# A change to a kernel

A Trainium2 kernel in raw Bass. Each change is traced through the code before it is run; then its result is given, and at the end why.

## The inputs

From the reference program:

~~~python
kernel_name = 'mk_prb_d1_jaxref_r8_c63ea5'
~~~

The reference program's inputs, by name, type and shape:

~~~text
L0_attn_x: float32 [4, 1024, 128]
L0_attn_W_attn: float32 [128, 384]
L0_attn_b_attn: float32 [384]
L0_attn_W_proj: float32 [128, 128]
L0_attn_b_proj: float32 [128]
L0_attn_score_gain: float32 []
L0_ffn_gate_w: float32 [128, 8]
L0_ffn_gate_b: float32 [8]
L0_ffn_w1: float32 [8, 128, 256]
L0_ffn_b1: float32 [8, 256]
L0_ffn_w2: float32 [8, 128, 256]
L0_ffn_b2: float32 [8, 256]
L0_ffn_wg: float32 [8, 256, 256]
L0_ffn_bg: float32 [8, 256]
L0_ffn_w3: float32 [8, 256, 128]
L0_ffn_b3: float32 [8, 128]
~~~

## The kernel

This version passes the check below. Parts that the changes do not touch are left out, as marked.

~~~python
from contextlib import ExitStack
import concourse.bass as bass
from concourse import mybir
F32 = mybir.dt.float32
BF16 = mybir.dt.bfloat16
I32 = mybir.dt.int32
ALU = mybir.AluOpType
ACT = mybir.ActivationFunctionType
AX = mybir.AxisListType.X
P = 128
LN_EPS = 1e-5
SMALL = 1e-6
HUGE = 1e30
TINY = 1e-37
HALF = 512
TERMS = ((0, 3, 0), (3, 5, 1), (5, 6, 2))
NK = 6
VW = 10
SUM_R, SUM_U = 8, 9
def wait(engine, semaphore, value):
    if isinstance(value, int) and value <= 0:
        return
    engine.wait_ge(semaphore, value)
def layer_kernel(nc, x, w_attn, b_attn, w_proj, b_proj, score_gain, gate_w, gate_b, w_expert, out):
    B, T, C = x.shape
    E, _, WW = w_expert.shape
    F = 2 * P
    H = 16
    D = C // H
    N = B * T
    NT = N // P
    TB = T // P
    assert C == P and D == 8 and F == 2 * P
    TOPK = 2
    R = 2 * P
# ... lines 36 to 40 left out
    NQ = B * H // 4
    CH = T // HALF
    STEPS = [(c, j) for c in range(CH) for j in range(TB) if P * j < HALF * (c + 1)]
    NS = len(STEPS)
    LOW = [max(0, P * j - HALF * c) for c, j in STEPS]
# ... lines 46 to 74 left out
    PIECE_AT, PIECE_COUNT = [[] for _ in range(ALL)], [{"V": 0, "A": 0}]
# ... lines 76 to 85 left out
    NU, AVLAG = 4, 2
    NXT, NWB, NYB = 6, 3, 4
# ... lines 88 to 97 left out
    NE = B - 1
# ... lines 99 to 104 left out
    for n in range(ALL):
        takers += [("piece", m) for m, _ in PIECE_AT[n]] + [("score", 4 * n + g) for g in range(2 if NARROW[n % NS] else 4)]
        for kind, i in FFN_AT[n]:
            takers += [("m1", i), ("m2", i)] if kind == "m" else [(kind, i)]
        takers += [("sums", b) for b in side(n, S_TURN)]
        takers += [("proj", CH * b + c) for c in range(CH) for b in side(n, S_PROJ + c)]
# ... lines 111 to 116 stand in the diff
            return ctx.enter_context(nc.sbuf_tensor(name, shape, dt))
        def sem(name):
# ... lines 119 to 125 stand in the diff
        r_d = dram("scales", [NE, H, TB, P])
# ... lines 127 to 132 stand in the diff
        by_tile = sb("same_expert_earlier_tile", [P, 2, NT + 1, E], BF16)
        causal = sb("causal", [P, P])
        usel = sb("usel", [P, VW])
# ... lines 136 to 138 left out
        iota_x = sb("iota_x", [P, NX + 1])
        wa = sb("wa", [P, 3 * C + E])
        wp = sb("wp", [P, C])
# ... lines 142 to 147 stand in the diff
        gain = sb("gain", [P, 1])
        gsign = sb("gsign", [P, 4])
        xn_row = sb("xn_row", [P, NT, XW])
        xn = xn_row[:, :, 0:C]
        xt_all = sb("xt_all", [P, 2 * NXT, XW])
        row_to = [sb(f"row_to{i}", [P, 4], I32) for i in range(2)]
        logit = sb("logit", [P, NT, E])
# ... lines 155 to 160 left out
        def late(name, shape, dt=F32):
            return weights.enter_context(nc.sbuf_tensor(name, shape, dt))
        wb = [late(f"wb{i}", [P, WW]) for i in range(NWB)]
        xT = [late(f"xT{i}", [P, 2, R]) for i in range(2)]
        x1 = [late(f"x1_{i}", [P, 2, R]) for i in range(2)]
        zT = [late(f"zT{i}", [P, 2, 2, R]) for i in range(2)]
        sT = [late(f"sT{i}", [P, 2, 2, R]) for i in range(2)]
# ... lines 168 to 177 stand in the diff
        parts = [weights.enter_context(nc.sbuf_tensor(f"parts{b}", [P, 2, 3, T], BF16)) for b in (0, 2)]
        parts.append(weights.enter_context(nc.sbuf_tensor("parts3", [P, 2, 3, T], BF16)))
        weights.close()
# ... lines 181 to 183 left out
        mrow, sums, fw = sb("mrow", [P, 1, H, TB]), sb("sums", [P, 2, P]), sb("fw", [P, 3, P])
        yT, scale = sb("yT", [P, T]), sb("scale", [P, T])
        sb("rest_of_early", [P, 6 * T + B * T - NT * C - 6 * P - 2 * T - pad])
# ... lines 187 to 205 stand in the diff
        s_ready, u_ready, w_done, w_mask = sem("scores_ready"), sem("u_ready"), sem("w_done"), sem("w_masked")
        r_ready = [sem(f"r_ready{i}") for i in range(NU)]
        used = sem("u_and_r_used")
        acc_ev = sem("acc_evacuated")
        y_out, s_out = [sem("y_stored0"), sem("y_stored1")], [sem("sums_stored0"), sem("sums_stored1")]
        p_ready, p_used = sem("piece_ready"), {"V": sem("piece_used_vec"), "A": sem("piece_used_act")}
        fx = [sem(f"ffn_x_in{i}") for i in range(NXT)]
        fy = [sem(f"ffn_y_out{i}") for i in range(2)]
        mm = {n: sem(f"ffn_{n}_done") for n in ("tx", "m1", "m2", "ga", "gb", "my")}
# ... lines 215 to 218 left out
        sc_out, sc_in = sem("scales_stored"), sem("scales_in")
        y_in, yn_ready, proj = [sem(f"y_in{b}") for b in range(B)], sem("yn_ready"), sem("proj")
        x_again, res_x, res_y = sem("x_in_again"), sem("x_and_bias"), sem("attention_added")
        res_p, res_v = sem("experts_added_pool"), sem("experts_added_vec")
        gathered = [sem(f"gathered{b}") for b in range(B)]
        res_out = sem("result_out")
        phase = ExitStack()
        def tmp(name, shape, dt=F32):
            return phase.enter_context(nc.sbuf_tensor(name, shape, dt))
# ... lines 228 to 233 stand in the diff
        rt.insert(4, None)
        m_b = tmp("m_b", [P, NT, E], BF16)
        n_b = tmp("n_b", [P, 2, P], BF16)
        eq = [tmp(f"eq{i}", [P, E, 8 >> i]) for i in range(4)]
        rs = tmp("rs", [P, 12, NT])
        rx = tmp("rx", [P, NX + 1, E])
        rxs = tmp("rxs", [P, NX + 1])
# ... lines 241 to 250 stand in the diff
        W = [tmp(f"W{i}", [P, 4, HALF]) for i in range(NU)]
        yq = [tmp(f"yq{i}", [P, CH, HALF]) for i in range(2)]
        yb = [tmp(f"yb{i}", [P, 4, C]) for i in range(2)]
        assert 2 * CH * HALF + NYB * 2 * C <= 3 * T
        if 3 * T - 2 * CH * HALF - NYB * 2 * C:
            tmp("rest_of_parts", [P, 3 * T - 2 * CH * HALF - NYB * 2 * C])
        junk = {e: [tmp(f"junk_{e}{i}", [P, HALF], BF16) for i in range(2)] for e in "VA"}
# ... lines 258 to 264 stand in the diff
        flat = [bk[:, :, :].rearrange("p a n -> p (a n)") for bk in bank]
        row = lambda v: v.rearrange("(a n) -> a n", a=1)
# ... lines 267 to 277 stand in the diff
        def score(n, g):
            w = HALF - LOW[n % NS]
            if not NARROW[n % NS]:
# ... lines 281 to 300 left out
        def piece_sums(engine, b, to):
            for e in "VA":
                wait(engine, p_used[e], PIECE_COUNT[NP * 4 * (b + 1)][e])
            wait(engine, ms_t, b)
            by_n = msum[:, :, :, :].rearrange("p (b q) g n -> p n b (q g)", b=B)
            bs = slice(b, b + 1)
            for n in range(TB):
                if n == TB - 1:
                    engine.memset(to[:, :, :, n], 0.0).then_inc(m_row, 1)
                elif TB - 1 + n < MCOLS:
# ... lines 311 to 335 stand in the diff
            for b in range(B):
                wait(sp, x_in[b % 2], b // 2 * 16)
                sp.dma_start(x_t[:, b * TB:(b + 1) * TB, :], x_v[:, b * TB:(b + 1) * TB, :]).then_inc(x_in[b % 2], 16)
            sp.wait_ge(c_pool, 13)
            xs_t = xs_d.rearrange("(i p m) c -> i p m c", p=P, m=2)
            for k in range(NYB):
                tiles = xs_t[k::NYB].rearrange("i p m c -> p i (m c)")
# ... lines 343 to 368 stand in the diff
                    sp.dma_start(s_q[q, k], yq[par][at::32, :, :].rearrange("g c n -> g (c n)")).then_inc(s_out[par], 16)
# ... lines 370 to 388 stand in the diff
                        te[0:1, i:i + 3], engines=[mybir.EngineType.SP],
                        min_val=0, max_val=E - 1, skip_runtime_bounds_check_because="te is a minimum with E - 1")[1]
                if i >= NWB:
# ... lines 392 to 399 left out
            T_AT = [max(SCATTERS // PER_STEP + 1, STEP_OF["tx", i // 2] - 4) for i in range(NX)]
            for n in range(ALL):
                q, at = divmod(n, NS)
# ... lines 403 to 409 stand in the diff
                    if T_AT[i] == n:
                        if i == 0:
# ... lines 412 to 415 left out
                for b in side(n, S_SUMS + 1):
                    for par in range(2):
                        sp.wait_ge(s_out[par], 64 * (b + 1) + par)
# ... lines 419 to 471 left out
        def _(pool):
# ... lines 473 to 497 left out
            pool.tensor_tensor(eq[0][:, :, :], of_e[:, :, 0:8], of_e[:, :, 8:16], ALU.add).then_inc(c_tile, 1)
            for k, w in enumerate((4, 2, 1)):
                pool.wait_ge(c_tile, k + 1)
                pool.tensor_tensor(eq[k + 1][:, :, 0:w], eq[k][:, :, 0:w], eq[k][:, :, w:2 * w], ALU.add).then_inc(c_tile, 1)
            pool.wait_ge(c_tile, 4)
            for k in range(2):
                pool.tensor_copy(by_tile[:, k, :, :], eq[3][:, :, 0].unsqueeze(1).to_broadcast([P, NT + 1, E])).then_inc(c_tile, 1)
            for k in range(2):
# ... lines 506 to 514 stand in the diff
                if t == 0:
                    wait(pool, xs_out, 16 * k * NT)
# ... lines 517 to 522 left out
            def x_and_bias(b):
                pool.wait_ge(x_again, 16)
                pool.wait_ge(w_late, 48)
                some = xr[:, b * TB:(b + 1) * TB, :]
# ... lines 527 to 549 left out
            for n in range(ALL):
# ... lines 551 to 566 left out
                for p in range(2):
                    if by_pool(n, p):
# ... lines 569 to 572 left out
                        some = slot[:, 2 * p:2 * p + 2, 0:w]
# ... lines 574 to 584 left out
        def _(act):
# ... lines 586 to 588 left out
            act.dma_start(bv[:, :], rows_of(row(b_attn[2 * C:3 * C]), C)).then_inc(w_in, 16)
            act.dma_start(wa[:, 3 * C:], gate_w).then_inc(w_in, 16)
            act.dma_start(bgate[:, :], rows_of(row(gate_b), E)).then_inc(w_late, 16)
            act.dma_start(wp[:, :], w_proj).then_inc(w_late, 16)
            act.dma_start(bp[:, :], rows_of(row(b_proj), C)).then_inc(w_late, 16)
            def root(k, tiles):
                act.wait_ge(ln_v, LN_VAR[k])
                act.activation(lnw[:, 1, tiles], lnw[:, 0, tiles], ACT.Sqrt).then_inc(ln_s, 1)
# ... lines 597 to 638 stand in the diff
            def evacuate(kind, k):
                if kind == "tx":
                    n = len(tiles_of(k))
                    act.wait_ge(mm["tx"], k + 1)
                    wait(act, mm["m2"], 2 * k - 2)
                    act.copy(xT[k % 2][:, 0:n, :].rearrange("p m t -> p (m t)"), bank_of("tx", k)[:, 0:n * R]).then_inc(ev["tx"], 1)
                if kind == "m":
                    act.wait_ge(mm["m1"], k + 1)
                    wait(act, ev["m2"], k - 1)
                    for h in range(2):
                        last = act.activation(x1[k % 2][:, h, :], bank_of("m1", k)[:, h * R:(h + 1) * R], ACT.Identity,
                                              bias=wb[k % NWB][:, IN_B1 + h:IN_B1 + h + 1])
                    last.then_inc(ev["m1"], 1)
                if kind in ("ga", "gb"):
                    h = int(kind == "gb")
                    act.wait_ge(mm[kind], k + 1)
                    wait(act, mm["my"], k - 1)
                    for i in tiles_of(k):
                        last = act.activation(sT[k % 2][:, h, i % 2, :], bank_of(kind, k)[:, i % 2 * R:(i % 2 + 1) * R], ACT.Silu,
                                              bias=wb[i % NWB][:, IN_BG + h:IN_BG + h + 1])
                    last.then_inc(ev[kind], 1)
            for n in range(ALL + AVLAG + 2):
                y = n - AVLAG - 1
                if y >= 0 and y % NS in ENDS:
# ... lines 663 to 669 stand in the diff
                    act.copy(yq[q % 2][:, STEPS[y % NS][0], :], acc).then_inc(acc_ev, 1)
                if n < ALL:
                    for m, e in PIECE_AT[n]:
                        if e == "A":
                            act.wait_ge(p_ready, m + 1)
                            k_th, at = PIECE_COUNT[m]["A"], 0
                            wait(act, p_used["A"], k_th - 1)
# ... lines 677 to 692 left out
                for p in range(2):
                    if 0 <= y < ALL and not by_pool(y, p):
# ... lines 695 to 698 left out
                        some = W[y % NU][:, 2 * p:2 * p + 2, 0:HALF - LOW[y % NS]]
                        act.activation(some, some, ACT.Square).then_inc(r_ready[y % NU], 1)
        @block.tensor
        def _(pe):
# ... lines 703 to 774 stand in the diff
                return last
            def ffn(kind, k):
                if kind == "m":
# ... lines 778 to 780 left out
                    for part, at in (("m1", IN_W1), ("m2", IN_W2)):
                        wait_bank(pe, part, k)
# ... lines 783 to 787 left out
                to = bank_of(kind, k)
# ... lines 789 to 794 left out
                for i in tiles_of(k):
                    w, at = wb[i % NWB], i % 2 * R
# ... lines 797 to 804 left out
                    if kind == "my":
                        for m in range(2):
                            cols = slice(at + m * C, at + (m + 1) * C)
                            for h in range(2):
                                last = pe.matmul(to[:, cols], sT[k % 2][:, h, i % 2, m * P:(m + 1) * P],
# ... lines 810 to 821 stand in the diff
                        for g, t, k, w, _ in PIECES[m % NP]:
                            last = pe.matmul(piece(m)[:, at:at + w], QS[par][in_rows[g % 2], g // 2, P * t:P * (t + 1)],
# ... lines 824 to 832 left out
                if n < ALL:
# ... lines 834 to 839 left out
                    for c in range(CH):
                        for b in side(n, S_PROJ + c):
                            pe.wait_ge(yn_ready, b + 1)
                            wait_bank(pe, "proj", CH * b + c)
                            for t in range(TB // CH):
                                at = (c * (TB // CH) + t) * P
# ... lines 846 to 880 left out
                last.then_inc(proj, 1)
        @block.vector
# ... lines 883 to 894 stand in the diff
            def following(instruction):
                in_order[0] += 1
                instruction.then_inc(ln_v, 1)
                vec.wait_ge(ln_v, in_order[0])
            def mean_and_var(b):
                vec.wait_ge(x_in[b % 2], 16 * (b // 2 + 1))
                for t in range(b * TB, (b + 1) * TB):
                    last = vec.bn_stats(st[:, t, :], x_t[:, t, :])
                following(last)
# ... lines 904 to 910 stand in the diff
                vec.wait_ge(ln_s, k + 1)
                following(vec.reciprocal(lnw[:, 2, tiles], lnw[:, 1, tiles]))
                following(vec.tensor_tensor(lnw[:, 3, tiles], lnw[:, 0, tiles], lnw[:, 2, tiles], ALU.mult))
# ... lines 914 to 942 stand in the diff
                instructions[-1].then_inc(route, 1)
                vec.wait_ge(route, steps[0])
# ... lines 945 to 951 stand in the diff
            chain(vec.tensor_reduce(rs[:, 1, :], rt[1][:, :, :], AX, ALU.min))
            chain(vec.tensor_tensor(rt[2][:, :, :], e_of, by_e(rs[:, 1, :]), ALU.is_equal))
# ... lines 954 to 958 left out
            chain(vec.tensor_tensor(rt[5][:, :, :], e_of, by_e(rs[:, 3, :]), ALU.is_equal),
                  vec.tensor_tensor(rs[:, 4, :], rs[:, 2, :], rs[:, 0, :], ALU.subtract))
# ... lines 961 to 969 stand in the diff
            a, k = 0, 1
            for b_ in (1, 2, 3):
# ... lines 972 to 982 left out
            chain(*[vec.tensor_tensor(to, rt[3][:, :, :], chosen[:, :, :], ALU.mult)
                    for to, chosen in ((rt[0][:, :, :], rt[2]), (rt[1][:, :, :], rt[5]))])
# ... lines 985 to 1006 stand in the diff
            vec.tensor_tensor(gsign[:, 3:4], gsign[:, 2:3], gsign[:, 2:3], ALU.mult).then_inc(s_gain, 1)
            vec.wait_ge(s_gain, 5)
            def evacuate(kind, k):
                if kind == "m":
                    vec.wait_ge(mm["m2"], k + 1)
                    vec.wait_ge(ev["m1"], k + 1)
                    wait(vec, mm["gb"], k // 2 - 1)
# ... lines 1014 to 1017 left out
                if kind == "my":
                    vec.wait_ge(mm["my"], k + 1)
                    wait(vec, fy[k % 2], 64 * (k // 2))
                    for i in tiles_of(k):
                        at = slice(i % 2 * 2, i % 2 * 2 + 2)
# ... lines 1023 to 1044 left out
            for n in range(ALL):
                for m, e in PIECE_AT[n]:
                    if e == "V":
                        vec.wait_ge(p_ready, m + 1)
                        k_th, at = PIECE_COUNT[m]["V"], 0
# ... lines 1050 to 1072 left out
                for c in range(CH):
                    for b in side(n, S_PROJ + c):
                        vec.wait_ge(proj, CH * b + c + 1)
                        vec.wait_ge(res_x, b + 1)
                        some = xr[:, b * TB + c * TB // CH:b * TB + (c + 1) * TB // CH, :]
# ... lines 1078 to 1094 left out
            for c in range(CH):
                vec.wait_ge(proj, CH * NE + c + 1)
                some = xr[:, NE * TB + c * TB // CH:NE * TB + (c + 1) * TB // CH, :]
# ... lines 1098 to 1100 left out
def expert_rows(np, w1, b1, w2, b2, wg, bg, w3, b3):
    E, C, F = w1.shape
# ... lines 1103 to 1105 left out
def kernel(**inputs):
# ... lines 1107 to 1112 left out
    for name, a in [(n, inputs[n]) for n in _INS] + [("experts", expert_rows(np, *of_ffn))]:
# ... lines 1114 to 1117 left out
        args.append(nc.dram_tensor("in_" + name, a.shape, mybir.dt.from_np(a.dtype), kind="ExternalInput").ap())
    shape = np.asarray(inputs["L0_attn_x"]).shape
    args.append(nc.dram_tensor("out", shape, F32, kind="ExternalOutput").ap())
# ... lines 1121 to 1123 left out
~~~

## The check

Each version is built for the chip and then run in the instruction-level simulator with its race detector on. The run must end, and the outputs must be finite and agree with the reference within bounds. A version can fail by a data race, a semaphore race, a deadlock, NaN or inf, wrong values, a read of memory that it has not written, or a refusal by the build. The simulator fills memory that was never written with NaN and refuses most reads of bytes that still belong to an earlier tile. The race detector takes semaphore waits and drains, with what follows from them, as order. Queue order serves between TensorE's matmuls and transposes, except in the row-tile case below; on another engine it does not order a compute instruction's write after an earlier compute instruction's read, whatever the distance. It also counts as data races, when nothing orders them, two engines on one PSUM bank and 32-partition quadrant, reads included; two matmuls from different row tiles of one tiling mode into one bank and quadrant; and two Pool instructions in which different Q7 cores both read or both write the same 16 partitions, the cores being counted from each operand's start partition. A wait on an engine's compute instruction covers its earlier compute instructions. Most reads of SBUF or PSUM bytes last written under another tensor's name are refused, padding included.

## Change 1, to the kernel above

~~~diff
--- before.py
+++ after.py
@@ -111,6 +111,14 @@
     PLACE = {who: k for k, who in enumerate(takers)}
     B_POOL = 2
     ROUTE_M, ROUTE_PLACES, ROUTE_STEPS = 12, 24, 27
+    QUAD_LOADS = 2 * (1 + 3 + 2 * 2 + 2) + 1
+    CASTS = [(0, 1, 0), (0, 0, 0), (0, 1, 1), (0, 0, 1), (0, 1, 2), (0, 0, 2), (1, 1, 0), (1, 0, 0), (1, 1, 1), (1, 0, 1),
+             (1, 1, 2), (1, 0, 2)] + [(b, k, p) for b in (2, 3) for p in range(3) for k in (1, 0)]
+    LESS = [who for who in CASTS if who[2] < 2]
+    cast_of = lambda b, k, p: CASTS.index((b, k, p)) + 1
+    less_of = lambda b, k, p: LESS.index((b, k, p)) + 1
+    KQ_AT = {(0, 1): 0, (0, 0): 1, (1, 1): 0, (1, 0): 1, (2, 1): 3, (2, 0): 0, (3, 1): 1, (3, 0): 3}
+    KQ_PRIOR = {(1, 1): (0, 1), (1, 0): (0, 0), (2, 0): (1, 1), (3, 1): (1, 0), (3, 0): (2, 1)}
     ctx = ExitStack()
     with ctx:
         def sb(name, shape, dt=F32):
@@ -119,7 +127,7 @@
             return ctx.enter_context(nc.semaphore(name))
         def dram(name, shape, dt=F32):
             return nc.dram_tensor(name, shape, dt, kind="Internal").ap()
-        qk_d = dram("qk_stacked", [2, B * P, NK, T], BF16)
+        qk_d = dram("qk_parts", [2, B * P, 3, T], BF16)
         v_d = dram("v_stationary", [NQ, P, TB, 4 * VW])
         y_d = dram("attention_of_v", [B * H, D, T])
         s_d = dram("sums_of_r_and_u", [2, B * H, T])
@@ -127,6 +135,8 @@
         xs_d = dram("sorted_x", [NX * R, XW])
         ys_d = dram("weighted_y", [N * TOPK + NYB * R, C])
         ident = sb("ident", [P, P])
+        minus = [sb(f"minus_{n}", [P, P], BF16) for n in "qk"]
+        gneg = sb("gneg", [P, 1])
         ones = sb("ones", [P, P])
         tri = sb("earlier", [P, P], BF16)
         ones_b = sb("ones_b", [P, P], BF16)
@@ -142,6 +152,7 @@
         bq = sb("bq", [P, 1])
         bq_s = sb("bq_s", [P, 1])
         bv = sb("bv", [P, C])
+        wv, bv_q = sb("wv", [P, C + E]), sb("bv_q", [P, C])
         sel = sb("sel", [P, TB, C])
         bgate = sb("bgate", [P, E])
         bp = sb("bp", [P, C])
@@ -168,10 +179,9 @@
         weights.close()
         xr = xn
         x_t = weights.enter_context(nc.sbuf_tensor("x_t", [P, NT, C], F32))
-        qkf = x_t[:, :, :].rearrange("p n c -> p (n c)").rearrange("p (a s t) -> p a s t", a=2, s=2)
         early = weights.enter_context(ExitStack())
         early.enter_context(nc.sbuf_tensor("before_vb", [P, 3 * T], F32))
-        vb = [early.enter_context(nc.sbuf_tensor(f"vb{i}", [P, 4, TB, 4, VW], F32)) for i in range(2)]
+        vb = [early.enter_context(nc.sbuf_tensor(f"vb{i}", [P, 4, TB, VW, 4], F32)) for i in range(2)]
         early.enter_context(nc.sbuf_tensor("behind_vb", [P, 3 * T - 2 * 4 * TB * 4 * VW], F32))
         xnT_all = early.enter_context(nc.sbuf_tensor("xnT_all", [P, B, T], F32))
         early.close()
@@ -187,19 +197,18 @@
         xt = [xt_all[:, 2 * i:2 * i + 2, :] for i in range(NXT)]
         bank = [ctx.enter_context(nc.psum_tensor(f"bank{i}", [P, 2, HALF], F32)) for i in range(4)]
         c_pool, c_vec, c_tile = sem("constants_pool"), sem("constants_vec"), sem("tile_constants")
+        wv_set = sem("v_weights_set")
         w_in, w_ffn = sem("small_weights_in"), [sem(f"expert_in{i}") for i in range(NWB)]
         x_in, w_late = [sem("x_in0"), sem("x_in1")], sem("late_weights_in")
-        xn_ready = sem("xn_ready")
+        xn_ready = [sem(f"xn_ready{b}") for b in range(B)]
         s_gain = sem("gain_sign")
         ln_v, ln_s = sem("ln_vector"), sem("ln_sqrt")
         tr_done, xnT_ready = sem("xn_transposed"), sem("xnT_ready")
         q_mm, k_mm, v_mm = sem("q_mm"), sem("k_mm"), sem("v_mm")
-        qk_f = sem("qk_float_ready")
         v_ev, lg_ev, k_mean, m_mm = sem("v_evacuated"), sem("logits_evacuated"), sem("k_mean"), sem("k_mean_mm")
-        part_a, part_b = sem("part_rounded"), sem("second_part_rounded_vec")
-        part_v, part_p = [[sem(f"{n}_{e}") for e in ("pool", "vec")] for n in ("part_rest", "last_part_rounded")]
+        minus_set, part_cast, part_less = sem("minus_set"), sem("part_rounded"), sem("part_taken_off")
         part_out = [sem(f"parts_stored{b}") for b in range(B)]
-        v_out = [sem("v_stored0"), sem("v_stored1")]
+        v_out = [sem(f"v_stored{b}") for b in range(B)]
         route, r_mm, r_exp = sem("route"), sem("route_mm"), sem("route_exp")
         z_out, row_end, xs_out = sem("xs_emptied"), sem("row_ends"), sem("xs_scattered")
         qk_in = [sem("quad_in0"), sem("quad_in1")]
@@ -228,6 +237,7 @@
         st = tmp("st", [P, NT, 6])
         mv = tmp("mv", [P, NT, 2])
         lnw = tmp("lnw", [P, 5, NT])
+        shift = tmp("shift", [P, NT])
         ksum = tmp("ksum", [P, B])
         k_off = tmp("k_off", [P, B])
         rt = [tmp(f"rt{i}", [P, NT, E]) for i in range(6) if i != 4]
@@ -241,10 +251,8 @@
         rc = tmp("rc", [P, E, NLIM])
         rce = tmp("rce", [P, 4, E])
         phase.close()
-        phase.enter_context(nc.sbuf_tensor("before_rest", [P, NU * 4 * HALF - 2 * T], F32))
-        qk0 = tmp("qk0", [P, 2, T])
-        rest = [tmp(f"rest{i}", [P, 2, T]) for i in range(2)]
-        tmp("before_parts1", [P, NU * 4 * HALF - 4 * T])
+        phase.enter_context(nc.sbuf_tensor("before_vb2", [P, 2 * NU * 4 * HALF - 2 * 4 * TB * 4 * VW], F32))
+        vb += [tmp(f"vb{i}", [P, 4, TB, VW, 4]) for i in (2, 3)]
         parts.insert(1, tmp("parts1", [P, 2, 3, T], BF16))
         phase.close()
         U = [tmp(f"U{i}", [P, 4, HALF]) for i in range(NU)]
@@ -258,7 +266,7 @@
         QS = [tmp(f"QS{i}", [P, 2, T], BF16) for i in range(2)]
         KS = [tmp(f"KS{i}", [P, 2, T], BF16) for i in range(2)]
         in_rows = [slice(64 * r, 64 * r + NK * D) for r in range(2)]
-        VS = [tmp(f"VS{i}", [P, TB, 4, VW]) for i in range(2)]
+        VS = [tmp(f"VS{i}", [P, TB, VW, 4]) for i in range(2)]
         phase.close()
         x_v = x.rearrange("b (t p) c -> p (b t) c", p=P)
         out_v = out.rearrange("b (t p) c -> p (b t) c", p=P)
@@ -267,11 +275,11 @@
         s_q = s_d.rearrange("k (q g) t -> q k g t", g=4)
         VG = C + E
         in_bank = HALF // VG
-        v_banks = lambda par: [(t, min(in_bank, TB - t), (bank[par][:, 0, :], bank[par][:, 1, :], bank[2][:, par, :])[t // in_bank])
-                               for t in range(0, TB, in_bank)]
+        V_CHUNKS = [(b, t, min(in_bank, TB - t)) for b in range(B) for t in range(0, TB, in_bank)]
+        v_bank = lambda k: bank[2][:, k % 2, :]
         v_tiles = lambda at, n: at[:, 0:n * VG].rearrange("p (t c) -> p t c", c=VG)
-        v_bias = bv[:, :].unsqueeze(1).to_broadcast([P, TB, C])
-        qk_q = qk_d.rearrange("s (q hh r d) k t -> s q r (d k) hh t", hh=2, r=2, d=D)
+        v_bias = bv_q[:, :].unsqueeze(1).to_broadcast([P, TB, C])
+        qk_q = qk_d.rearrange("s (q hh r d) k t -> s q r d k hh t", hh=2, r=2, d=D)
         def rows_of(ap, n):
             return ap.to_broadcast([P, n])
         bank_of = lambda *who: bank[PLACE[who] % NBANK // 2][:, PLACE[who] % NBANK % 2, :]
@@ -311,25 +319,8 @@
                     engine.tensor_tensor(to[:, :, :, n], by_n[:, n, bs, :], by_n[:, TB - 1 + n, bs, :], ALU.add).then_inc(m_row, 1)
                 else:
                     engine.tensor_copy(to[:, :, :, n], by_n[:, n, bs, :]).then_inc(m_row, 1)
-        rounds = [(0, 0), (0, 1), (1, 0), (2, 0), (1, 1), (3, 0), (2, 1)]
-        rounded = lambda b, n, s: 2 * rounds.index((b, n)) + 2 - s
-        B_PARTS = 3
-        by_vec = lambda b: int(b >= B_PARTS)
-        taken = lambda b, s: 2 * (b - B_PARTS * by_vec(b)) + 2 - s
-        qk_at = lambda b, s: qk0[:, s, :] if b == 0 else qkf[:, b % 2, s, :]
-        LN_VAR = (3, 15)
-        def take_off(engine, b, s, n):
-            e, par = by_vec(b), b % 2
-            if n == 0:
-                engine.wait_ge(part_a, rounded(b, 0, s))
-                if b >= 2:
-                    engine.wait_ge(part_p[0], taken(b - 2, s))
-                engine.tensor_tensor(rest[par][:, s, :], qk_at(b, s), parts[b][:, s, 0, :], ALU.subtract).then_inc(part_v[e], 1)
-            else:
-                engine.wait_ge(*((part_b, taken(b, s)) if e else (part_a, rounded(b, 1, s))))
-                engine.wait_ge(part_v[e], taken(b, s))
-                engine.tensor_tensor(parts[b][:, s, 2, :], rest[par][:, s, :], parts[b][:, s, 1, :],
-                                     ALU.subtract).then_inc(part_p[e], 1)
+        LN_VAR = (3, 11, 22)
+        LN_SCALE, LN_SHIFT = (8, 16, 27), 17
         block = ctx.enter_context(nc.Block())
         @block.sync
         def _(sp):
@@ -343,26 +334,27 @@
                 sp.dma_start(tiles, xt[k].rearrange("p m c -> p (m c)").unsqueeze(1).to_broadcast([P, tiles.shape[1], 2 * XW]),
                              ).then_inc(z_out, 16)
             def store_v(b):
-                sp.wait_ge(v_ev, b + 1)
-                for hq in range(4):
-                    sp.dma_start(v_d[b * 4 + hq].rearrange("p t n -> p (t n)"),
-                                 vb[b % 2][:, hq].rearrange("p t g n -> p (t g n)")).then_inc(v_out[b % 2], 16)
+                sp.wait_ge(c_vec, 2 + 2 * B + 1)
+                sp.wait_ge(v_ev, (b + 1) * len(V_CHUNKS) // B)
+                sp.dma_start(v_d[b * 4:(b + 1) * 4].rearrange("q p t n -> p q (t n)"),
+                             vb[b][:, :, :, :, :].rearrange("p q t n g -> p q (t n g)")).then_inc(v_out[b], 16)
             def store_parts(b):
-                of_b = parts[b]
-                for n in range(3):
-                    for s in (1, 0):
-                        if n == 2:
-                            sp.wait_ge(part_p[by_vec(b)], taken(b, s))
-                        else:
-                            sp.wait_ge(*((part_b, taken(b, s)) if n and by_vec(b) else (part_a, rounded(b, n, s))))
-                        k, to, part = TERMS[2 - n if s else n]
-                        some = of_b[:, 1, 0:to - k, :] if s else of_b[:, 0, part:part + 1, :].to_broadcast([P, to - k, T])
-                        sp.dma_start(qk_d[s, b * P:(b + 1) * P, k:to, :], some).then_inc(part_out[b], 16)
-            def load_quad(q, par):
-                for r in range(2):
-                    sp.dma_start(QS[par][in_rows[r], :, :], qk_q[0, q, r]).then_inc(qk_in[par], 16)
-                    sp.dma_start(KS[par][in_rows[r], :, :], qk_q[1, q, r]).then_inc(qk_in[par], 16)
-                sp.dma_start(VS[par][:, :, :, :].rearrange("p t g n -> p t (g n)"), v_d[q]).then_inc(qk_in[par], 16)
+                for s in (1, 0):
+                    sp.wait_ge(part_cast, cast_of(b, s, 2))
+                    sp.dma_start(qk_d[s, b * P:(b + 1) * P, :, :], parts[b][:, s, :, :]).then_inc(part_out[b], 16)
+            def load_rows(q, par, r):
+                at = 64 * r
+                for k, to, part in TERMS:
+                    n = to - k
+                    if n == 3:
+                        sp.dma_start(KS[par][at:at + n * D, :, :], qk_q[1, q, r].rearrange("d k hh t -> (d k) hh t")).then_inc(qk_in[par], 16)
+                    for i in range(n):
+                        if n < 3:
+                            sp.dma_start(KS[par][at + i:at + n * D:n, :, :], qk_q[1, q, r][:, i, :, :]).then_inc(qk_in[par], 16)
+                        sp.dma_start(QS[par][at + i:at + n * D:n, :, :], qk_q[0, q, r][:, part, :, :]).then_inc(qk_in[par], 16)
+                    at += n * D
+            def load_v(q, par):
+                sp.dma_start(VS[par][:, :, :, :].rearrange("p t n g -> p t (n g)"), v_d[q]).then_inc(qk_in[par], 16)
             def store_quad(q, par):
                 sp.wait_ge(acc_ev, (q + 1) * CH)
                 for k, at in enumerate((SUM_R, SUM_U)):
@@ -370,19 +362,25 @@
                 for g in range(4):
                     sp.dma_start(y_d[q * 4 + g], yq[par][32 * g:32 * g + D, :, :].rearrange("p c n -> p (c n)"),
                                  ).then_inc(y_out[par], 16)
+            store_parts(0)
             store_v(0)
             store_v(1)
-            store_parts(0)
+            sp.wait_ge(part_out[0], 32)
+            sp.wait_ge(v_out[0], 16)
+            for r in range(2):
+                load_rows(0, 0, r)
+            load_v(0, 0)
             store_v(2)
             store_v(3)
-            sp.wait_ge(part_out[0], 96)
-            sp.wait_ge(v_out[0], 64 + 1)
-            load_quad(0, 0)
-            load_quad(1, 1)
-            for b in range(1, B):
+            store_parts(1)
+            for r in range(2):
+                load_rows(1, 1, r)
+            load_v(1, 1)
+            for b in range(2, B):
                 store_parts(b)
             for b in range(B):
-                sp.wait_ge(part_out[b], 96)
+                sp.wait_ge(part_out[b], 32)
+                sp.wait_ge(v_out[b], 16)
             def load_expert(i):
                 if i % 3 == 0:
                     chosen[:] = nc.values_load_multi_w_load_instructions(
@@ -403,7 +401,10 @@
                 if at == 3 and 0 < q < NQ - 1:
                     store_quad(q - 1, (q - 1) % 2)
                     sp.wait_ge(used, q * NS)
-                    load_quad(q + 1, (q - 1) % 2)
+                    load_rows(q + 1, (q - 1) % 2, 0)
+                if at == 5 and 0 < q < NQ - 1:
+                    load_rows(q + 1, (q - 1) % 2, 1)
+                    load_v(q + 1, (q - 1) % 2)
                 for i in range(NX):
                     if W_AT[i] == n:
                         load_expert(i)
@@ -506,9 +507,10 @@
                 pool.wait_ge(c_tile, 5 + k)
                 pool.affine_select(out=by_tile[:, k, :, :], in_=by_tile[:, k, :, :], compare_op=ALU.is_gt, fill=0.0,
                                    base=-P * k, pattern=[[E, NT + 1], [1, E]], channel_multiplier=-1).then_inc(c_tile, 1)
-            for b, n in ((0, 0), (0, 1), (1, 0), (2, 0), (1, 1), (2, 1)):
-                for s in (1, 0):
-                    take_off(pool, b, s, n)
+            pool.wait_ge(ln_v, LN_SCALE[2])
+            for t in range(2 * TB, 3 * TB):
+                last = pool.tensor_scalar(xn[:, t, :], x_t[:, t, :], mv[:, t, 0:1], lnw[:, 3, t:t + 1], ALU.subtract, ALU.mult)
+            last.then_inc(xn_ready[2], 1)
             pool.wait_ge(z_out, 16 * 4)
             pool.wait_ge(route, ROUTE_STEPS)
             def scatter(k, t):
@@ -597,42 +599,67 @@
             def keep_xnT(b):
                 act.wait_ge(tr_done, b + 1)
                 act.activation(xnT_all[:, b, :], flat[3], ACT.Identity, accum_out=ksum[:, b:b + 1]).then_inc(xnT_ready, 1)
-            def keep_qk(b):
+            def k_center(b):
                 act.wait_ge(m_mm, b + 1)
-                act.activation(k_off[:, b:b + 1], bank[2][:, int(b == 0), 0:1], ACT.Copy, scale=-1.0 / T).then_inc(k_mean, 1)
-                act.wait_ge(k_mm, b + 1)
-                act.wait_ge(k_mean, b + 1)
-                act.activation(qk_at(b, 1), flat[int(b == 0)], ACT.Identity, bias=k_off[:, b:b + 1]).then_inc(qk_f, 1)
-                act.wait_ge(q_mm, b + 1)
-                act.activation(qk_at(b, 0), flat[3], ACT.Identity, scale=gsign[:, 0:1], bias=bq_s[:, 0:1]).then_inc(qk_f, 1)
-            def round_part(b, n):
-                for s in (1, 0):
-                    act.wait_ge(*((part_v[0], taken(b, s)) if n else (qk_f, 2 * b + 2 - s)))
-                    act.copy(parts[b][:, s, n, :], rest[b % 2][:, s, :] if n else qk_at(b, s)).then_inc(part_a, 1)
+                act.activation(k_off[:, b:b + 1], bank[2][:, 1, HALF - B + b:HALF - B + b + 1], ACT.Copy, scale=-1.0 / T).then_inc(k_mean, 1)
+            def part(b, s, p):
+                if p:
+                    act.wait_ge(part_less, less_of(b, s, p - 1))
+                else:
+                    act.wait_ge(k_mm if s else q_mm, b + 1)
+                if s:
+                    act.wait_ge(k_mean, b + 1)
+                    act.activation(parts[b][:, 1, p, :], flat[KQ_AT[b, 1]], ACT.Identity, bias=k_off[:, b:b + 1]).then_inc(part_cast, 1)
+                else:
+                    act.activation(parts[b][:, 0, p, :], flat[KQ_AT[b, 0]], ACT.Identity, scale=gsign[:, 0:1],
+                                   bias=bq_s[:, 0:1]).then_inc(part_cast, 1)
             root(0, slice(0, TB))
             act.wait_ge(w_in, 16 * 5)
             act.activation(gsign[:, 0:1], gain[:, :], ACT.Sign).then_inc(s_gain, 1)
             act.activation(gsign[:, 1:2], gain[:, :], ACT.Abs).then_inc(s_gain, 1)
             act.wait_ge(s_gain, 1)
             act.activation(bq_s[:, :], bq[:, :], ACT.Copy, scale=gsign[:, 0:1]).then_inc(s_gain, 1)
+            act.activation(gneg[:, :], gsign[:, 0:1], ACT.Copy, scale=-1.0).then_inc(minus_set, 1)
+            for to, some in ((wv[:, 0:C], wa[:, 2 * C:3 * C]), (bv_q[:, :], bv[:, :])):
+                act.copy(to.rearrange("p (q d g) -> p q d g", q=4, d=D), some.rearrange("p (q g d) -> p q d g", q=4, d=D)).then_inc(wv_set, 1)
+            act.copy(wv[:, C:C + E], wa[:, 3 * C:3 * C + E]).then_inc(wv_set, 1)
+            act.wait_ge(c_pool, 13)
+            act.activation(minus[1][:, :], ident[:, :], ACT.Copy, scale=-1.0).then_inc(minus_set, 1)
+            act.wait_ge(minus_set, 1)
+            act.activation(minus[0][:, :], ident[:, :], ACT.Copy, scale=gneg[:, 0:1]).then_inc(minus_set, 1)
             act.wait_ge(s_gain, 3)
             keep_xnT(0)
-            root(1, slice(TB, NT))
-            keep_qk(0)
-            round_part(0, 0)
-            for b in range(1, B):
-                keep_xnT(b)
-            round_part(0, 1)
-            keep_qk(1)
-            round_part(1, 0)
-            keep_qk(2)
-            for stored in v_out:
-                act.wait_ge(stored, 64 * (B // 2) + 1)
-            round_part(2, 0)
-            round_part(1, 1)
-            keep_qk(3)
-            round_part(3, 0)
-            round_part(2, 1)
+            root(1, slice(TB, 2 * TB))
+            k_center(0)
+            act.wait_ge(ln_v, LN_SHIFT)
+            for t in range(TB, 2 * TB):
+                last = act.activation(xn[:, t, :], x_t[:, t, :], ACT.Identity, scale=lnw[:, 3, t:t + 1], bias=shift[:, t:t + 1])
+            last.then_inc(xn_ready[1], 1)
+            part(0, 1, 0)
+            part(0, 0, 0)
+            root(2, slice(2 * TB, NT))
+            keep_xnT(1)
+            for p in (1, 2):
+                part(0, 1, p)
+                part(0, 0, p)
+            keep_xnT(2)
+            k_center(1)
+            part(1, 1, 0)
+            keep_xnT(3)
+            part(1, 0, 0)
+            for p in (1, 2):
+                part(1, 1, p)
+                part(1, 0, p)
+            for b in (0, 1):
+                act.wait_ge(v_out[b], 16)
+            k_center(2)
+            for p in range(3):
+                part(2, 1, p)
+                part(2, 0, p)
+            k_center(3)
+            for p in range(3):
+                part(3, 1, p)
+                part(3, 0, p)
             act.wait_ge(route, ROUTE_M)
             act.activation(rs[:, 5, :], rs[:, 4, :], ACT.Exp).then_inc(r_exp, 1)
             act.wait_ge(route, ROUTE_STEPS)
@@ -663,7 +690,7 @@
                     q = y // NS
                     act.wait_ge(used, y + 1)
                     if q == 0:
-                        act.wait_ge(part_out[1], 96)
+                        act.wait_ge(part_out[1], 32)
                     if q >= 2:
                         act.wait_ge(y_out[q % 2], 64 * (q // 2) + q % 2)
                         act.wait_ge(s_out[q % 2], 32 * (q // 2) + q % 2)
@@ -703,72 +730,99 @@
             pe.wait_ge(c_pool, 13)
             pe.wait_ge(w_in, 16 * 5)
             def turn_xn(b):
-                pe.wait_ge(xn_ready, b + 1)
+                pe.wait_ge(xn_ready[b], 1)
+                wait(pe, xnT_ready, b)
                 for t in range(TB):
                     last = pe.transpose(flat[3][:, t * P:(t + 1) * P], xn[:, b * TB + t, :], ident[:, :])
                 last.then_inc(tr_done, 1)
-            def v_and_logits(b):
-                for t, n, at in v_banks(b % 2):
-                    for k in range(n):
-                        last = pe.matmul(at[:, k * VG:(k + 1) * VG], xnT_all[:, b, (t + k) * P:(t + k + 1) * P],
-                                         wa[:, 2 * C:3 * C + E], start=True, stop=True)
+            def v_and_logits(k):
+                b, t, n = V_CHUNKS[k]
+                pe.wait_ge(xnT_ready, b + 1)
+                pe.wait_ge(wv_set, 3)
+                wait(pe, v_ev, k - 1)
+                wait(pe, lg_ev, k - 1)
+                for i in range(n):
+                    last = pe.matmul(v_bank(k)[:, i * VG:(i + 1) * VG], xnT_all[:, b, (t + i) * P:(t + i + 1) * P],
+                                     wv[:, :], start=True, stop=True)
                 last.then_inc(v_mm, 1)
             def k_sum(b):
-                pe.matmul(bank[2][:, int(b == 0), 0:1], wa[:, C:2 * C], ksum[:, b:b + 1], start=True, stop=True).then_inc(m_mm, 1)
+                pe.wait_ge(xnT_ready, b + 1)
+                pe.matmul(bank[2][:, 1, HALF - B + b:HALF - B + b + 1], wa[:, C:2 * C], ksum[:, b:b + 1], start=True, stop=True).then_inc(m_mm, 1)
             def k_or_q(b, s):
+                if (b, s) in KQ_PRIOR:
+                    pe.wait_ge(part_cast, cast_of(*KQ_PRIOR[b, s], 2))
+                elif b:
+                    pe.wait_ge(xnT_ready, B)
                 for c in range(CH):
-                    last = pe.matmul(bank[int(b == 0) if s else 3][:, c, :], wa[:, s * C:(s + 1) * C],
+                    last = pe.matmul(bank[KQ_AT[b, s]][:, c, :], wa[:, s * C:(s + 1) * C],
                                      xnT_all[:, b, c * HALF:(c + 1) * HALF], start=True, stop=True)
                 last.then_inc(k_mm if s else q_mm, 1)
+            def less(b, s, p):
+                pe.wait_ge(part_cast, cast_of(b, s, p))
+                for c in range(CH):
+                    last = pe.matmul(bank[KQ_AT[b, s]][:, c, :], minus[s][:, :], parts[b][:, s, p, c * HALF:(c + 1) * HALF],
+                                     start=False, stop=True, skip_group_check=True)
+                last.then_inc(part_less, 1)
             turn_xn(0)
-            pe.wait_ge(xnT_ready, 1)
             k_sum(0)
             k_or_q(0, 1)
             k_or_q(0, 0)
+            turn_xn(1)
             v_and_logits(0)
-            pe.wait_ge(qk_f, 2)
-            turn_xn(1)
-            pe.wait_ge(xnT_ready, 2)
+            pe.wait_ge(minus_set, 3)
+            less(0, 1, 0)
+            less(0, 0, 0)
+            v_and_logits(1)
+            less(0, 1, 1)
+            less(0, 0, 1)
             turn_xn(2)
-            v_and_logits(1)
-            pe.wait_ge(xnT_ready, 3)
-            turn_xn(3)
-            pe.wait_ge(v_ev, 1)
-            v_and_logits(2)
-            pe.wait_ge(xnT_ready, 4)
-            pe.wait_ge(v_ev, 2)
-            v_and_logits(3)
-            pe.wait_ge(v_ev, 3)
             k_sum(1)
             k_or_q(1, 1)
             k_or_q(1, 0)
-            pe.wait_ge(qk_f, 3)
+            v_and_logits(2)
+            turn_xn(3)
+            v_and_logits(3)
+            less(1, 1, 0)
+            for k in (4, 5, 6):
+                v_and_logits(k)
+            less(1, 0, 0)
+            for k in (7, 8):
+                v_and_logits(k)
+            less(1, 1, 1)
+            for k in (9, 10, 11):
+                v_and_logits(k)
+            less(1, 0, 1)
             k_sum(2)
             k_or_q(2, 1)
-            pe.wait_ge(qk_f, 4)
             k_or_q(2, 0)
+            less(2, 1, 0)
+            k_sum(3)
+            k_or_q(3, 1)
+            less(2, 0, 0)
             pe.wait_ge(route, ROUTE_M)
+            pe.wait_ge(v_ev, len(V_CHUNKS))
             pe.wait_ge(c_tile, 8)
             m_all = m_b[:, :, :].rearrange("p t e -> p (t e)")
             for k in range(2):
-                last = pe.matmul(bank[1][:, 1, k * P:(k + 1) * P], m_all[:, k * P:(k + 1) * P], ones_b[:, :], start=True, stop=True)
+                last = pe.matmul(bank[2][:, 1, k * P:(k + 1) * P], m_all[:, k * P:(k + 1) * P], ones_b[:, :], start=True, stop=True)
             last.then_inc(r_mm, 1)
+            less(2, 1, 1)
             pe.wait_ge(route, ROUTE_M + 1)
             for k in range(2):
-                pe.matmul(bank[1][:, 0, 0:(NT + 1) * E], n_b[:, k, :], by_tile[:, k, :, :].rearrange("p t e -> p (t e)"),
+                pe.matmul(bank[2][:, 0, 0:(NT + 1) * E], n_b[:, k, :], by_tile[:, k, :, :].rearrange("p t e -> p (t e)"),
                           start=(k == 0), stop=False)
-            pe.matmul(bank[1][:, 0, 0:NT * E], tri[:, :], m_all, start=False, stop=True).then_inc(r_mm, 1)
-            pe.wait_ge(qk_f, 5)
-            k_sum(3)
-            k_or_q(3, 1)
-            pe.wait_ge(qk_f, 6)
+            pe.matmul(bank[2][:, 0, 0:NT * E], tri[:, :], m_all, start=False, stop=True).then_inc(r_mm, 1)
+            less(2, 0, 1)
             k_or_q(3, 0)
+            for p in range(2):
+                less(3, 1, p)
+                less(3, 0, p)
             def average(n, p, of_u):
                 q, (c, j), lo = n // NS, STEPS[n % NS], LOW[n % NS]
                 for r in range(2):
                     g = 2 * p + r
                     last = pe.matmul(acc[32 * g:32 * g + VW, lo:HALF],
-                                     usel[:, :] if of_u else VS[q % 2][:, j, g, :],
+                                     usel[:, :] if of_u else VS[q % 2][:, j, :, g],
                                      (U if of_u else W)[n % NU][:, g, 0:HALF - lo],
                                      start=(j == 0 and of_u == bool(p)), stop=(n % NS in ENDS and of_u != bool(p)),
                                      skip_group_check=True)
@@ -810,12 +864,12 @@
                                                  w[:, IN_W3 + h * C:IN_W3 + (h + 1) * C], start=(h == 0), stop=(h == 1))
                 last.then_inc(mm[kind], 1)
             pe.wait_ge(route, ROUTE_PLACES)
-            pe.wait_ge(qk_f, 2 * B)
+            pe.wait_ge(part_cast, len(CASTS))
             for n in range(ALL + AVLAG):
                 q, par = n // NS, n // NS % 2
                 if n < ALL:
                     if n % NS == 0:
-                        pe.wait_ge(qk_in[par], (q // 2 + 1) * (16 * 5))
+                        pe.wait_ge(qk_in[par], (q // 2 + 1) * 16 * QUAD_LOADS)
                     for m, _ in PIECE_AT[n]:
                         wait_bank(pe, "piece", m)
                         at = 0
@@ -883,12 +937,11 @@
         def _(vec):
             vec.memset(usel[:, :], 0.0).then_inc(c_vec, 1)
             vec.memset(msum[:, :, :, :], 0.0).then_inc(c_vec, 1)
-            for par in range(2):
-                vec.memset(vb[par][:, :, :, :, :], 0.0).then_inc(c_vec, 1)
-            vec.wait_ge(c_vec, 4)
+            for of_b in vb:
+                vec.memset(of_b[:, :, :, SUM_R, :], 1.0).then_inc(c_vec, 1)
+                vec.memset(of_b[:, :, :, SUM_U, :], 0.0).then_inc(c_vec, 1)
+            vec.wait_ge(c_vec, 2)
             vec.memset(usel[:, SUM_U:SUM_U + 1], 1.0).then_inc(c_vec, 1)
-            for par in range(2):
-                vec.memset(vb[par][:, :, :, :, SUM_R], 1.0).then_inc(v_out[par], 1)
             for n, stored in enumerate((y_out, s_out)):
                 vec.memset(k_off[:, n:n + 1], 0.0).then_inc(stored[1], 1)
             in_order = [0]
@@ -904,7 +957,7 @@
                 for t in range(b * TB, (b + 1) * TB):
                     last = vec.bn_aggr(mv[:, t, :], st[:, t, :])
                 following(last)
-            def normalised(k, b0, b1):
+            def scale_of(k, b0, b1):
                 tiles = slice(b0 * TB, b1 * TB)
                 following(vec.tensor_scalar(lnw[:, 0, tiles], mv[:, tiles, 1], LN_EPS, None, ALU.add))
                 assert in_order[0] == LN_VAR[k], in_order
@@ -914,29 +967,36 @@
                 following(vec.tensor_tensor(lnw[:, 4, tiles], lnw[:, 3, tiles], lnw[:, 1, tiles], ALU.add))
                 following(vec.reciprocal(lnw[:, 2, tiles], lnw[:, 4, tiles]))
                 following(vec.tensor_scalar(lnw[:, 3, tiles], lnw[:, 2, tiles], 2.0, None, ALU.mult))
-                for b in range(b0, b1):
-                    for t in range(b * TB, (b + 1) * TB):
-                        last = vec.tensor_scalar(xn[:, t, :], x_t[:, t, :], mv[:, t, 0:1], lnw[:, 3, t:t + 1], ALU.subtract, ALU.mult)
-                    last.then_inc(xn_ready, 1)
+                assert in_order[0] == LN_SCALE[k], in_order
+            def normalised(b):
+                for t in range(b * TB, (b + 1) * TB):
+                    last = vec.tensor_scalar(xn[:, t, :], x_t[:, t, :], mv[:, t, 0:1], lnw[:, 3, t:t + 1], ALU.subtract, ALU.mult)
+                last.then_inc(xn_ready[b], 1)
+            by_quad = lambda ap: ap.rearrange("p t (q n) -> p t q n", q=4)
+            def keep_v_and_logits(k):
+                b, t, n = V_CHUNKS[k]
+                vec.wait_ge(v_mm, k + 1)
+                at = v_tiles(v_bank(k), n)
+                vec.tensor_tensor(logit[:, b * TB + t:b * TB + t + n, :], at[:, :, C:VG],
+                                  bgate[:, :].unsqueeze(1).to_broadcast([P, n, E]), ALU.add).then_inc(lg_ev, 1)
+                vec.tensor_tensor(vb[b][:, :, t:t + n, 0:D, :].rearrange("p q t d g -> p t q (d g)"), by_quad(at[:, :, 0:C]),
+                                  by_quad(v_bias[:, 0:n, :]), ALU.add).then_inc(v_ev, 1)
             mean_and_var(0)
-            normalised(0, 0, 1)
-            for b in range(1, B):
-                mean_and_var(b)
-            normalised(1, 1, B)
+            scale_of(0, 0, 1)
+            normalised(0)
+            mean_and_var(1)
+            scale_of(1, 1, 2)
+            batch1 = slice(TB, 2 * TB)
+            following(vec.scalar_tensor_tensor(shift[:, batch1], mv[:, batch1, 0], -1.0, lnw[:, 3, batch1], ALU.mult, ALU.mult))
+            assert in_order[0] == LN_SHIFT, in_order
+            mean_and_var(2)
+            mean_and_var(3)
+            scale_of(2, 2, 4)
+            normalised(3)
             vec.wait_ge(w_late, 48)
-            vec.wait_ge(w_in, 16 * 5)
-            for b in range(B):
-                par = b % 2
-                vec.wait_ge(v_mm, b + 1)
-                vec.wait_ge(v_out[par], 64 * (b // 2) + 1)
-                heads = lambda ap, hq: ap[:, :, hq * 4 * D:(hq + 1) * 4 * D].rearrange("p t (g d) -> p t g d", d=D)
-                for t, n, at in v_banks(par):
-                    vec.tensor_tensor(logit[:, b * TB + t:b * TB + t + n, :], v_tiles(at, n)[:, :, C:VG],
-                                      bgate[:, :].unsqueeze(1).to_broadcast([P, n, E]), ALU.add).then_inc(lg_ev, 1)
-                    for hq in range(4):
-                        last = vec.tensor_tensor(vb[par][:, hq, t:t + n, :, 0:D], heads(v_tiles(at, n), hq),
-                                                 heads(v_bias[:, 0:n, :], hq), ALU.add)
-                last.then_inc(v_ev, 1)
+            vec.wait_ge(wv_set, 3)
+            for k in range(len(V_CHUNKS)):
+                keep_v_and_logits(k)
             steps = [0]
             def chain(*instructions):
                 steps[0] += 1
@@ -945,7 +1005,7 @@
             by_e = lambda v: v.unsqueeze(2).to_broadcast([P, NT, E])
             e_of = iota8[:, :].unsqueeze(1).to_broadcast([P, NT, E])
             vec.wait_ge(c_pool, 13)
-            vec.wait_ge(lg_ev, B * len(v_banks(0)))
+            vec.wait_ge(lg_ev, len(V_CHUNKS))
             chain(vec.tensor_reduce(rs[:, 0, :], logit[:, :, :], AX, ALU.max))
             chain(vec.tensor_tensor(rt[0][:, :, :], logit[:, :, :], by_e(rs[:, 0, :]), ALU.is_equal))
             chain(vec.tensor_tensor(rt[1][:, :, :], rt[0][:, :, :], e_of, ALU.mult))
@@ -961,9 +1021,9 @@
             chain(vec.tensor_tensor(m_b[:, :, :], rt[2][:, :, :], rt[5][:, :, :], ALU.add))
             assert steps[0] == ROUTE_M, steps
             vec.wait_ge(r_mm, 1)
-            chain(vec.tensor_copy(n_b[:, :, :].rearrange("p k n -> p (k n)"), bank[1][:, 1, 0:NT * E]))
+            chain(vec.tensor_copy(n_b[:, :, :].rearrange("p k n -> p (k n)"), bank[2][:, 1, 0:NT * E]))
             vec.wait_ge(r_mm, 2)
-            before = bank[1][:, 0, 0:(NT + 1) * E].rearrange("p (t e) -> p t e", e=E)
+            before = bank[2][:, 0, 0:(NT + 1) * E].rearrange("p (t e) -> p t e", e=E)
             chain(vec.tensor_tensor(rc[:, :, :], before[:, NT, :].unsqueeze(2).to_broadcast([P, E, NLIM]),
                                     iota_t[:, :].unsqueeze(1).to_broadcast([P, E, NLIM]), ALU.is_gt))
             chain(vec.tensor_reduce(rce[:, 0, :], rc[:, :, :], AX, ALU.add))
@@ -985,22 +1045,13 @@
             chain(*[vec.tensor_reduce(rs[:, 7 + k, :], rt[k][:, :, :], AX, ALU.add) for k in range(TOPK)])
             chain(vec.tensor_copy(pos[:, :, :], rs[:, 7:9, :]))
             assert steps[0] == ROUTE_PLACES, steps
-            def parts_of(b):
-                for s in (1, 0):
-                    take_off(vec, b, s, 0)
-                for s in (1, 0):
-                    vec.wait_ge(part_v[1], taken(b, s))
-                    vec.tensor_copy(parts[b][:, s, 1, :], rest[b % 2][:, s, :]).then_inc(part_b, 1)
-                for s in (1, 0):
-                    take_off(vec, b, s, 1)
-            for b in range(B_PARTS, B):
-                parts_of(b)
             vec.wait_ge(r_exp, 1)
             chain(vec.tensor_scalar(rs[:, 6, :], rs[:, 5, :], 1.0, None, ALU.add))
             chain(vec.reciprocal(prob[:, :, 0], rs[:, 6, :]))
             chain(vec.tensor_tensor(prob[:, :, 1], rs[:, 5, :], prob[:, :, 0], ALU.mult))
             assert steps[0] == ROUTE_STEPS, steps
-            vec.wait_ge(part_p[0], 2 * B_PARTS)
+            for b in (2, 3):
+                vec.wait_ge(v_out[b], 16)
             vec.wait_ge(s_gain, 2)
             vec.reciprocal(gsign[:, 2:3], gsign[:, 1:2]).then_inc(s_gain, 1)
             vec.wait_ge(s_gain, 4)
~~~

### Trace

1. Hunks in order.
- Constants: QUAD_LOADS, CASTS, LESS, KQ_AT and KQ_PRIOR are new.
- DRAM: qk_d shrinks to three parts per side.
- SBUF: `minus`, `gneg`, `wv` and `bv_q` are added; vb becomes [P,4,TB,VW,4], with four copies; qk0, rest and qkf go; `shift` is new; VS takes the vb order.
- Semaphores: wv_set, xn_ready per batch, minus_set, part_cast, part_less, v_out per batch.
- PSUM: v chunks go to bank[2][:, k%2], k_sum to bank[2][:, 1, 508+b], k and q to bank[KQ_AT], routing to bank[2].
- SP: store_v, store_parts, load_rows and load_v are rewritten.
- Pool: normalises batch 2 instead of taking parts off.
- ACT: `part`, `k_center`, the minus and wv setup, and batch 1 normalising.
- PE: `less`, chunked v, and a new order.
- DVE: new LN order, keep_v_and_logits per chunk, parts_of removed, waits on v_out[2] and v_out[3].

2. Shapes. `m_all[:, k * P:(k + 1) * P]` for k in 0, 1, beside `bank[...][:, 1, 0:NT * E]`, gives NT*E = 256. With `of_e[:, :, 0:8]` and `iota8`, E = 8, so NT = 32; with B = 4, TB = 8 and T = 1024. VG = 136, in_bank = 512 // 136 = 3. V_CHUNKS has 3, 3, 2 tiles per batch, 12 chunks. A chunk fills at most columns 0..407; k_sum uses 508..511. The bytes are disjoint.

3. Layer-norm counts. Batch 0: bn_stats 1, bn_aggr 2, variance 3 = LN_VAR[0], then reciprocal 4, product 5, sum 6, reciprocal 7, doubling 8 = LN_SCALE[0]. Batch 1: 9, 10, 11, up to 16, shift 17 = LN_SHIFT. Batches 2 and 3: 18 to 21, 22, up to 27. All three agree. ACT computes x*scale + shift with shift = -mean*scale, which is right.

4. Do the counters part_cast and part_less follow their lists? ACT issues (0,1,0),(0,0,0),(0,1,1),(0,0,1),(0,1,2),(0,0,2), the same pattern for batch 1, and then p-major for 2 and 3: this is CASTS. PE issues less in (0,1,0),(0,0,0),(0,1,1),(0,0,1),(1,1,0),(1,0,0),(1,1,1),(1,0,1), then the same for 2 and 3, which is LESS. Counts close.

5. Is the in-place subtraction right? The first matmul is `start=True`, setting the bits of its columns; `less` uses start=False into the same tensor, so it adds. The Trainium skill's PSUM page says a start elsewhere in that bank would clear the bits. Between k_or_q(b,s) and its last less, bank[KQ_AT] receives nothing else: bank[3] takes k(2) only after turn_xn(3) and `pe.wait_ge(xnT_ready, B)`. For k the PSUM holds K - part and the next cast adds k_off again, giving the remainder. For q, minus[0] = -sign*I, and scaling by sign gives -part. Arithmetic holds for nonzero gain.

6. Reuse of k and q banks. k_or_q(1,1) over bank[0] waits for cast (0,1,2); (1,0) waits for (0,0,2); (2,0) for (1,1,2); (3,1) for (1,0,2); (3,0) for (2,1,2). Each previous ACT reader is covered.

7. Quad loads. Per row half: the n=3 term has 1 + 3 loads, n=2 has 2 + 2, n=1 has 1 + 1, so 10. Two halves plus V is 21 = QUAD_LOADS. K row at+i+n*d holds part i of dimension d; Q row at+i+n*d holds `part`; the pairs are the six products. c_vec ends at 2 + 8 + 1 = 11, which is what store_v awaits.

8. Hang check. PE needs xn_ready[1] from ACT, which needs k_center(0), which needs k_sum(0), issued before. keep_xnT(3) on ACT needs turn_xn(3), which stands behind v_and_logits(2), waiting v_ev 1 from DVE; DVE needs only v_mm, wv_set and w_late there. ACT's wait on v_out[0], v_out[1] needs v_ev 6, and PE's chunks up to 5 need casts (1,1,0) already issued. No cycle.

9. bank[2][:, 1] is shared by three engines: PE (odd chunks, k_sum), DVE (odd chunks), ACT (k_center). Start with batch 0. k_sum(0) writes; k_center(0) reads on ACT. v_and_logits(1) writes the bank after `less(0, 1, 0)`, which waits for part_cast 1, issued by ACT behind its own wait on k_mean 1. That closes.

10. Is k_sum(1) ordered after DVE's read of chunk 1? DVE reads bank[2][:, 1] in keep_v_and_logits(1), after `vec.wait_ge(v_mm, k + 1)` = 2, and marks its end with lg_ev 2 and v_ev 2. PE after v_and_logits(1) runs less(0,1,1) and less(0,0,1), which wait on part_cast 3 and 4 from ACT; turn_xn(2), which waits on xn_ready[2] and xnT_ready 2; then k_sum(1), whose one wait is `pe.wait_ge(xnT_ready, b + 1)` = 2. xn_ready[2] comes from Pool after ln_v 27, and DVE signals 27 before any keep_v_and_logits. ACT's casts and keep_xnT(1) hang on PE and on ln_v 22 at most. None descends from lg_ev 2 or v_ev 2; the first PE wait for v_ev 2 is in v_and_logits(3), later. So PE's write of bank[2][:, 1, 509] and DVE's two reads of columns 0..407 of that same bank, all quadrants, are unordered.

11. Do disjoint columns save it? The Trainium skill's PSUM page says collisions go by bank and quadrant, with disjoint columns measured to collide too; the check counts them.

12. Other places of the same kind. v_and_logits(3) writes bank[2][:, 1] after v_ev 2, lg_ev 2 and turn_xn(3)'s xnT_ready 3. ACT signals xnT_ready 3 in keep_xnT(2), before `k_center(1)`, so ACT's read of column 509 is not ordered with chunk 3 either. k_sum(2) follows v_and_logits(11), which waits only for v_ev 10; the waits for casts in less(1,0,1) say nothing of DVE's read of chunk 11. k_center(1) against DVE's chunk 1 is also two engines reading one bank without order.

13. Routing: `pe.wait_ge(v_ev, len(V_CHUNKS))` stands before the bank[2] routing matmuls, covering DVE.

14. Weighing. Counts, part arithmetic, loads and progress close. The earliest fault is step 10's pair, k_sum(1) against DVE's read of chunk 1, with no ordering chain on any schedule; step 12 adds others. The forecast is a data race on a PSUM bank.

Verdict before the run: it fails with a data race (chance of passing: 6 in 100).

### Result

The version failed with a data race.

~~~text
PsumBankConflict: PSUM bank conflict (core 0): PE WRITE(bank2) and the earlier DVE READ(bank2) both use PSUM bank 5, partitions 0-31, and nothing orders them: the earlier instruction is DVE instruction #116 and engine PE is only synchronized with DVE instructions through #104.
Prior Instruction I-10863 : DVE TensorTensor out=[dt.float32@vb0_set+120:[[1280, 128], [40, 3], [320, 4], [1, 32]]] in=[dt.float32@bank2_set+512:[[1024, 128], [136, 3], [1, 128]], dt.float32@bv_q_set:[[128, 128], [0, 3], [1, 128]]] op=AluOpType.add  update:S[v_evacuated]++1
Current Instruction I-5320 :  PE Matmult wait:S[xnT_ready]>=2 out=[dt.float32@bank2_set+1021:[[1024, 128], [1, 1]]] in=[dt.float32@ksum_set+1:[[4, 128], [1, 1]], dt.float32@wa_set+128:[[392, 128], [1, 128]]] start_tensor_calc=True stop_tensor_calc=True tile_size=(128, 128) tile_position=(0, 0)  update:S[k_mean_mm]++1
~~~

## Trying a fix

Step 10 found it: `k_sum(1)` writes column 1021 of bank2 (bank 5) while DVE #116, reading chunk 1 from offset 512, is covered only through #104. Step 12 names some siblings. Each needs a completion wait; `k_center(3)` is also moved to precede routing without deadlock.

~~~diff
--- before.py
+++ after.py
@@ -657,5 +657,6 @@
                 part(2, 1, p)
                 part(2, 0, p)
-            k_center(3)
+                if p == 0:
+                    k_center(3)
             for p in range(3):
                 part(3, 1, p)
@@ -777,4 +778,5 @@
             less(0, 0, 1)
             turn_xn(2)
+            pe.wait_ge(v_ev, 2)
             k_sum(1)
             k_or_q(1, 1)
@@ -782,4 +784,5 @@
             v_and_logits(2)
             turn_xn(3)
+            pe.wait_ge(k_mean, 2)
             v_and_logits(3)
             less(1, 1, 0)
@@ -793,4 +796,5 @@
                 v_and_logits(k)
             less(1, 0, 1)
+            pe.wait_ge(v_ev, len(V_CHUNKS))
             k_sum(2)
             k_or_q(2, 1)
@@ -802,4 +806,5 @@
             pe.wait_ge(route, ROUTE_M)
             pe.wait_ge(v_ev, len(V_CHUNKS))
+            pe.wait_ge(k_mean, B)
             pe.wait_ge(c_tile, 8)
             m_all = m_b[:, :, :].rearrange("p t e -> p (t e)")
~~~

The `v_ev` waits put DVE's reads before `k_sum(1)` and `k_sum(2)`; the `k_mean` waits put ACT's reads before chunk 3 and routing. With `k_center(3)` after the first casts of batch 2, its `k_sum(3)` needs only cast (2, 1, 0), so the wait for B closes no cycle. The main risk is a second fault in left-out lines, such as reuse of `vb2` and `vb3`. A pass is likely. Chance of passing: 77 in 100.

The patched version passed the check.

The run confirms the added order in the simulator; no chip ran it. It tested no hunk alone. The patch cures the fault and keeps the change. It gives up overlap: batch 1's key matmuls wait for DVE's chunk 1. The `v_ev` waits could also stand inside `k_sum`. "Needs only cast (2, 1, 0)" is false: `pe.wait_ge(v_ev, len(V_CHUNKS))` also precedes `k_sum(3)`.

## Why change 1 failed

The rule is in the check and in the Trainium skill's PSUM page: two engines on one bank and quadrant need an order between them, whatever the columns. Before change 1, `pe.wait_ge(v_ev, 3)` stood ahead of `k_sum(1)` and gave that order. By that page, a chip run could raise `PSUM_COLLISION` and give DVE wrong data when the two accesses overlap in time (not run).

The trace in hindsight. The forecast before the run was right. Step 10 decided it, and step 11 supplied the rule that disjoint columns do not help. The result bears out step 10 in that `xn_ready[2]` carries no hidden order. The further pairs of step 12 were not reported, since the first stops the run. The patched version keeps the key sums in `bank[2]` and orders those pairs too: through the `v_ev` waits and the `k_mean` wait ahead of chunk 3.

To carry over. When a small matmul result is placed in spare columns of a PSUM bank that another engine evacuates, check that its write waits for the last evacuation read of that bank and quadrant, whatever the columns, and that its own reader is ordered with the next users.
